# A change to a kernel

A Trainium2 kernel in raw Bass. Each change is traced through the code before it is run; then its result is given, and at the end why.

## The inputs

From the reference program:

~~~python
kernel_name = 'mk_recurrent_d2_jaxref_r8_09fd78'
~~~

The reference program's inputs, by name, type and shape:

~~~text
L0_attn_x: float32 [8, 256, 256]
L0_attn_Wq: float32 [256, 256]
L0_attn_Wk: float32 [256, 64]
L0_attn_Wv: float32 [256, 64]
L0_attn_Wo: float32 [256, 256]
L0_ffn_norm_w: float32 [256]
L0_ffn_gate_w: float32 [16, 256]
L0_ffn_gate_b: float32 [16]
L0_ffn_w1: float32 [16, 512, 256]
L0_ffn_b1: float32 [16, 512]
L0_ffn_w2: float32 [16, 256, 256]
L0_ffn_b2: float32 [16, 256]
L1_attn_wq: float32 [256, 256]
L1_attn_wk: float32 [256, 256]
L1_attn_wv: float32 [256, 256]
L1_attn_wo: float32 [256, 256]
L1_ffn_wq_gate: int32 [704, 256]
L1_ffn_s_gate: float32 [704]
L1_ffn_wq_up: int32 [704, 256]
L1_ffn_s_up: float32 [704]
L1_ffn_wq_down: int32 [256, 704]
L1_ffn_s_down: float32 [256]
~~~

## The kernel

This version passes the check below. Parts that the changes do not touch are left out, as marked.

~~~python
from contextlib import ExitStack
import numpy as np
import concourse.bass as bass
from concourse import mybir
ALU = mybir.AluOpType
ACT = mybir.ActivationFunctionType
AX = mybir.AxisListType
F32 = mybir.dt.float32
F32R = mybir.dt.float32r
BF16 = mybir.dt.bfloat16
I32 = mybir.dt.int32
U32 = mybir.dt.uint32
P = 128
B, T, D = 8, 256, 256
QT = T // P
KC = D // P
NT = B * QT
H0, G0, HD0 = 32, 8, 8
H1, HD1 = 16, 16
E, TOPK, I = 16, 4, 256
BLOCKS = NT * TOPK + E - 1
BPB = 12
HID = 704
HC = (HID + P - 1) // P
ROWS = [min(P, HID - c * P) for c in range(HC)]
EPS = 1e-5
BIG = float(2.0 ** 100)
ALPHA, LIMIT = 1.702, 7.0
NOT_A_LOGIT = -3.0e38
CHOSEN = 3.0e38
def build(nc, a, out):
    tokens = nc.dram_tensor("expert_tokens", [BLOCKS * P, 1], U32).ap()
    t_rows = nc.dram_tensor("normed_rows", [NT * P, D], F32).ap()
    y_rows = nc.dram_tensor("expert_rows", [BLOCKS * P, D], F32).ap()
    s_rows = nc.dram_tensor("attention_rows", [(NT + QT) * P, D], F32).ap()
    with ExitStack() as ctx:
        def sb(name, shape, dt=F32):
            return ctx.enter_context(nc.sbuf_tensor(name, shape, dt))
# ... lines 39 to 41 left out
        m["ident"] = sb("ident", [P, P])
# ... lines 43 to 48 left out
        m["block_expert"] = sb("block_expert", [1, BLOCKS], I32)
# ... lines 50 to 55 left out
        m["bank"] = [ctx.enter_context(nc.psum_tensor(f"bank{i}", [P, 512], F32)) for i in range(8)]
# ... lines 57 to 59 left out
def sems(nc, ctx, names):
    return {n: ctx.enter_context(nc.semaphore(n)) for n in names}
class Chain:
    def __init__(self, eng, sem, base=0):
        self.eng, self.sem, self.base, self.n = eng, sem, base, 0
    def then(self, ins):
        self.n += 1
        ins.then_inc(self.sem, 1)
        return ins
    def wait(self):
        self.eng.wait_ge(self.sem, self.base + self.n)
    def link(self, ins):
        self.then(ins)
        self.wait()
RSQRT_STEPS = 14
def rsqrt(nc, c, v, y, w):
    c.link(nc.vector.tensor_single_scalar(w.bitcast(I32), v.bitcast(I32), 1, ALU.logical_shift_right))
    c.link(nc.vector.tensor_scalar(y.bitcast(I32), w.bitcast(I32), -1.0, float(0x5F3759DF), ALU.mult, ALU.add))
    for _ in range(4):
        c.link(nc.vector.tensor_tensor(w, y, y, ALU.mult))
        c.link(nc.vector.scalar_tensor_tensor(out=w, in0=w, scalar=-0.5, in1=v, op0=ALU.mult, op1=ALU.mult))
        c.link(nc.vector.scalar_tensor_tensor(out=y, in0=w, scalar=1.5, in1=y, op0=ALU.add, op1=ALU.mult))
def route(nc, a, m, tokens, t_rows):
    x, mr, bank = m["x"], m["mean_rstd"], m["bank"]
    CH = 4
    with ExitStack() as ctx:
        def sb(name, shape, dt=F32):
            return ctx.enter_context(nc.sbuf_tensor(name, shape, dt))
# ... lines 88 to 120 left out
        before = sb("before", [P, P], BF16)
# ... lines 122 to 164 left out
        def _(pool):
            pool.memset(zeros[:], 0).then_inc(s["pool_set"], 1)
# ... lines 167 to 188 left out
        def _(act):
            with act.Fori(0, B) as b:
                act.wait_ge(s["t_turned"], 1 + b + 1)
                act.activation(tT[:].rearrange("p k t -> p (k t)"), bank[0][:], ACT.Copy).then_inc(s["t_cols"], 1)
            act.wait_ge(s["exp_in"], 1)
            act.activation(ex[:], ex[:], ACT.Exp).then_inc(s["exp_out"], 1)
# ... lines 195 to 282 left out
            c.link(dve.tensor_scalar(m["block_expert"][:], exp_n[:], float(E - 1), None, ALU.min))
CONSTS = 13
def weave(attention, other, steps):
    tick, attending, beside = 0, True, True
    while attending or beside:
        if attending:
            attending = next(attention, "end") != "end"
        for _ in range(steps.get(tick, 0) if attending else 1):
            beside = beside and next(other, "end") != "end"
        tick += 1
def batches(eng, batch):
    batch(0, 0, 0, 0)
    with eng.Fori(1, B - 1) as b:
        batch(b, b * BPB - BPB, b * (BPB // 2) - BPB // 2, BPB)
    done = (B - 2) * BPB
    batch(B - 1, done, done // 2, BLOCKS - done)
def layer0(nc, a, m, tokens, t_rows, y_rows, s_rows):
    x, mr, bank = m["x"], m["mean_rstd"], m["bank"]
    S, C, MISC, HB, TB, YB = bank[0:2], bank[2:4], bank[4], bank[5], bank[6], bank[7]
    HJ = H0 // 4
    QKV = D + 2 * G0 * HD0
    ROT = D + G0 * HD0
    ROW_FILLS, KEY_FILLS = 3 * HJ, 3 * G0
    EXPERTS_AT = {1: 1, 2: 3, 3: 4, 33: 4, 66: 1, 67: 2, 68: 2, 69: 2,
                  **{t: 1 for t in range(10, 33, 2)}, **{t: 1 for t in range(35, 66, 2)}}
    with ExitStack() as ctx:
        def sb(name, shape, dt=F32):
            return ctx.enter_context(nc.sbuf_tensor(name, shape, dt))
# ... lines 311 to 317 left out
        gathered = [s["gathered_even"], s["gathered_odd"]]
# ... lines 319 to 328 left out
        qT = sb("qT", [P, HJ, T], F32R)
# ... lines 330 to 342 left out
        rows_in = sb("rows_in", [P, 2, D])
        rows_no = sb("rows_no", [P, 2], U32)
        carrier = sb("carrier0", [P, 2])
        rowsT = sb("rowsT", [P, KC * P])
        gate = sb("gate", [P, I])
        lin = sb("lin", [P, I])
        tanh = sb("tanh", [P, I])
        actd = sb("actd", [P, I])
        actT = sb("actT", [P, KC * P])
# ... lines 352 to 356 left out
        def _(sp):
# ... lines 358 to 367 left out
                sp.dma_start(w2[:, k, :], a["w2"][k * P:(k + 1) * P, :]).then_inc(s["experts_in"], 16)
            def batch(b, first, pairs, blocks):
                def attention():
                    for _ in range(34):
                        yield
                    for g in range(G0):
                        sp.wait_ge(s["key_scores"], 1 + KEY_FILLS * b + 3 * max(g - 1, 0))
                        if g == 0:
                            sp.wait_ge(s["max_rows"], 1 + 2 * b + 2)
                        sp.dma_start(m["shift"][0:1, g % 2, :, :].bitcast(F32),
                                     nmaxT[4 * g:4 * g + 4, :].bitcast(F32)).then_inc(shift_in[g % 2], 16)
                        for _ in range(4):
                            yield
                    for _ in range(5):
                        yield
                    sp.wait_ge(s["s_made"], 1 + b + 1)
                    sp.dma_start(s_rows.rearrange("(n p) d -> p n d", p=P)[:, bass.ds(b * QT, QT), :],
                                 s_sb[:]).then_inc(s["s_stored"], 16)
                    yield
                def experts():
                    for k in range(blocks + 1 if blocks else 0):
                        yield
                        if k < blocks:
                            yield
                        if k >= 1:
                            yield
                            sp.wait_ge(s["y_made"], 1 + first + k)
                            sp.dma_start(y_rows[bass.ds((first + k - 1) * P, P), :], y[:]).then_inc(s["y_stored"], 16)
                            yield
                weave(attention(), experts(), EXPERTS_AT)
# ... lines 398 to 403 left out
        def _(pool):
            def gather(n, u):
                nc.gpsimd.tensor_copy(rows_no[:, u:u + 1], m["block_tokens"][:, bass.ds(n, 1)]).then_inc(s["picked"], 1)
                pool.wait_ge(s["picked"], 1 + 2 * n + 2)
                nc.gpsimd.tensor_tensor(carrier[:, 1:2], carrier[:, 0:1], carrier[:, 0:1], ALU.add).then_inc(s["picked"], 1)
                nc.gpsimd.indirect_dma_start(rows_in[:, u, :], None, t_rows,
                                             bass.IndirectOffsetOnAxis(rows_no[:, u:u + 1], 0)).then_inc(gathered[u], 16)
            pool.memset(carrier[:], 0.0).then_inc(s["picked"], 1)
            pool.wait_ge(s["picked"], 1 + 1)
# ... lines 413 to 420 left out
            gather(1, 1)
            def batch(first, pairs, blocks, ahead):
                for k in range(blocks):
                    if k + 2 < blocks + ahead:
                        pool.wait_ge(s["rows_turned"], 1 + (first + k) + 1)
                        pool.wait_ge(gathered[k % 2], 16 * (pairs + k // 2 + 1))
                        gather(first + k + 2, k % 2)
            with pool.Fori(0, B - 2) as b:
                batch(b * BPB, b * (BPB // 2), BPB, 2)
            done = (B - 2) * BPB
            batch(done, done // 2, BLOCKS - done, 0)
            pool.wait_ge(gathered[0], 16 * ((BLOCKS + 1) // 2))
            pool.wait_ge(gathered[1], 16 * (BLOCKS // 2))
        @block.tensor
        def _(pe):
            pe.wait_ge(s["weights_in"], 16 * 4)
            def batch(b, first, pairs, blocks):
                def attention():
# ... lines 439 to 457 left out
                    for f in range(4):
                        if f == 0:
                            pe.wait_ge(s["stacked"], 1 + 2 * b + 2)
                        if f >= 2:
                            pe.wait_ge(s["q_cols"], 1 + 4 * b + f - 1)
                        for c in range(2):
                            for i in range(QT):
                                ins = pe.transpose(S[f % 2][:, (c * QT + i) * P:(c * QT + i + 1) * P],
                                                   qs[:, i, (2 * f + c) * P:(2 * f + c + 1) * P], m["ident"][:])
                        ins.then_inc(s["q_turned"], 1)
                        yield
# ... lines 469 to 475 left out
                    pe.wait_ge(s["k_cols"], 1 + 4 * b + 4)
                    pe.wait_ge(s["q_cols"], 1 + 4 * b + 4)
                    for f in range(ROW_FILLS):
                        hj, u = f // 3, f % 3
                        if f >= 2:
                            pe.wait_ge(s["row_max"], 1 + ROW_FILLS * b + f - 1)
                        o = S[f % 2]
                        if u == 0:
                            pe.matmul(o[:], qT[:, hj, 0:P], kT[:, hj // 4, :, 0:P], start=True, stop=False)
                            ins = pe.matmul(o[:], m["ident_bf"][:], m["row_mask"][:].unsqueeze(1).broadcast_to([P, 4, P]),
                                            start=False, stop=True)
# ... lines 487 to 491 left out
                        yield
                    pe.wait_ge(s["row_max"], 1 + ROW_FILLS * b + ROW_FILLS)
                    for i in range(QT):
                        ins = pe.transpose(MISC[0:H0, i * P:(i + 1) * P], nmax[:, i, :], m["ident"][:])
                    ins.then_inc(s["max_turned"], 1)
                    yield
                    def context(g):
                        h, o = g // 4, 32 * (g % 4)
                        pe.wait_ge(s["probs"], 1 + KEY_FILLS * b + 3 * g + 3)
                        if g == 4:
                            pe.wait_ge(s["ctx_out"], 1 + 4 * b + 2)
                        pe.matmul(C[0][o:o + 32, :], v[:, 0, g, :], p0[:, g % 2, :, 0:P], start=True, stop=True)
                        pe.matmul(C[1][o:o + 32, :], v[:, 0, g, :], p0[:, g % 2, :, P:T], start=True, stop=False)
                        pe.matmul(C[1][o:o + 32, :], v[:, 1, g, :], p1[:, g % 2, :, :],
                                  start=False, stop=True).then_inc(s["ctx_psum"], 1)
                    def turn_context(n):
                        pe.wait_ge(s["ctx_out"], 1 + 4 * b + 2 * (n // 2) + 2)
                        if n == 0:
                            pe.wait_ge(s["max_rows"], 1 + 2 * b + 2)
                        else:
                            pe.wait_ge(s["ctx_norm"], 1 + 4 * b + n)
                        for j in range(4):
                            ins = pe.transpose(MISC[:, j * P:(j + 1) * P], ctx_sb[:, n % 2, j * P:(j + 1) * P], m["ident"][:])
                        ins.then_inc(s["ctx_turned"], 1)
                    for g in range(G0):
                        pe.wait_ge(shift_in[g % 2], 1 + 16 * (G0 // 2 * b + g // 2 + 1))
                        for u in range(3):
                            f = 3 * g + u
# ... lines 520 to 554 left out
                    if blocks == 0:
                        pe.wait_ge(s["tokens_f"], 1)
                        pe.transpose(TB[:, 0:BLOCKS], back_f[:], m["ident"][0:BLOCKS, 0:BLOCKS]).then_inc(s["tokens_turned"], 1)
                    yield
                def experts():
                    for k in range(blocks + 1 if blocks else 0):
                        n = first + k
                        if k < blocks:
                            pe.wait_ge(gathered[k % 2], 16 * (pairs + k // 2 + 1))
                            pe.wait_ge(s["act_cols"], 1 + n - 1 if k >= 1 else 1 + n)
                            for c in range(KC):
                                ins = pe.transpose(TB[:, c * P:(c + 1) * P], rows_in[:, k % 2, c * P:(c + 1) * P], m["ident"][:])
                            ins.then_inc(s["rows_turned"], 1)
                        yield
                        if k < blocks:
                            if k == 0:
                                pe.wait_ge(s["experts_in"], 64)
                            expert[k % 2] = pe.value_load(m["block_expert"][0:1, bass.ds(n, 1)], min_val=0, max_val=E - 1)
                            e = expert[k % 2]
                            pe.wait_ge(s["rows_cols"], 1 + n + 1)
                            pe.wait_ge(s["lin_in"], 1 + n)
                            pe.matmul(HB[:], pick[:, bass.ds(e * P, P)], bias[:, 0:2 * I], start=True, stop=False)
                            for c in range(KC):
                                ins = pe.matmul(HB[:], rowsT[:, c * P:(c + 1) * P], w1[:, c, bass.ds(e * 2 * I, 2 * I)],
                                                start=False, stop=(c == KC - 1))
                            ins.then_inc(s["hidden"], 1)
                            yield
                        if k >= 1:
                            e = expert[(k - 1) % 2]
                            pe.wait_ge(s["acted"], 1 + n)
                            for c in range(KC):
                                ins = pe.transpose(TB[:, c * P:(c + 1) * P], actd[:, c * P:(c + 1) * P], m["ident"][:])
                            ins.then_inc(s["act_turned"], 1)
                            yield
                            pe.wait_ge(s["act_cols"], 1 + n)
                            pe.wait_ge(s["y_made"], 1 + n - 1)
                            pe.matmul(YB[:, 0:D], pick[:, bass.ds(e * P, P)], bias[:, 2 * I:], start=True, stop=False)
                            for c in range(KC):
                                ins = pe.matmul(YB[:, 0:D], actT[:, c * P:(c + 1) * P], w2[:, c, bass.ds(e * D, D)],
                                                start=False, stop=(c == KC - 1))
                            ins.then_inc(s["y_psum"], 1)
                            yield
# ... lines 597 to 600 left out
        def _(act):
            def batch(b, first, pairs, blocks):
                def attention():
                    yield
                    act.wait_ge(s["xn_turned"], 1 + b + 1)
                    act.activation(xnT[:].rearrange("p k t -> p (k t)"), MISC[:], ACT.Copy).then_inc(s["xn_cols"], 1)
                    yield
                    yield
                    yield
                    for f in range(4):
                        act.wait_ge(s["q_turned"], 1 + 4 * b + f + 1)
                        act.activation(qT[:, 2 * f:2 * f + 2, :].rearrange("p c t -> p (c t)"), S[f % 2][:],
                                       ACT.Copy).then_inc(s["q_cols"], 1)
                        yield
                    for _ in range(1 + ROW_FILLS + 1):
                        yield
                    for g in range(G0):
                        for u in range(3):
                            f = 3 * g + u
                            act.wait_ge(s["key_scores"], 1 + KEY_FILLS * b + f + 1)
                            if u == 0 and g >= 2:
                                act.wait_ge(s["ctx_psum"], 1 + G0 * b + g - 1)
                            if u < 2:
                                dst = p0[:, g % 2, 2 * u:2 * u + 2, :].rearrange("p j q -> p (j q)")
                            else:
                                dst = p1[:, g % 2, :, :].rearrange("p j q -> p (j q)")
                            act.activation(dst, S[f % 2][:], ACT.Exp, scale=float(HD0) ** -0.5).then_inc(s["probs"], 1)
                            yield
                        if g == 4:
                            evacuate(0)
                        yield
                    evacuate(1)
                    yield
                    yield
                    yield
                    act.wait_ge(s["s_psum"], 1 + b + 1)
                    act.wait_ge(s["s_stored"], 1 + 16 * b)
                    act.activation(s_sb[:].rearrange("p i d -> p (i d)"), MISC[:], ACT.Copy).then_inc(s["s_made"], 1)
                    yield
                def evacuate(h):
                    act.wait_ge(s["ctx_psum"], 1 + G0 * b + 4 * h + 4)
                    act.wait_ge(s["ctx_turned"], 1 + 4 * b + 2 * h)
                    for i in range(QT):
                        act.activation(ctx_sb[:, i, :], C[i][:], ACT.Copy).then_inc(s["ctx_out"], 1)
                def experts():
                    for k in range(blocks + 1 if blocks else 0):
                        n = first + k
                        if k < blocks:
                            act.wait_ge(s["rows_turned"], 1 + n + 1)
                            act.wait_ge(s["hidden"], 1 + n)
                            act.activation(rowsT[:], TB[:, 0:KC * P], ACT.Copy).then_inc(s["rows_cols"], 1)
                        yield
                        if k < blocks:
                            act.wait_ge(s["gate_in"], 1 + n + 1)
                            act.wait_ge(s["mid"], 1 + n)
                            act.activation(tanh[:], gate[:], ACT.Tanh, scale=ALPHA / 2).then_inc(s["tanh_done"], 1)
                            yield
                        if k >= 1:
                            act.wait_ge(s["act_turned"], 1 + n)
                            act.wait_ge(s["y_psum"], 1 + n - 1)
                            act.activation(actT[:], TB[:, 0:KC * P], ACT.Copy).then_inc(s["act_cols"], 1)
                            yield
                            act.wait_ge(s["y_psum"], 1 + n)
                            act.wait_ge(s["y_stored"], 1 + 16 * (n - 1))
                            act.activation(y[:], YB[:, 0:D], ACT.Copy).then_inc(s["y_made"], 1)
                            yield
                weave(attention(), experts(), EXPERTS_AT)
            batches(act, batch)
        @block.vector
        def _(dve):
            V = nc.vector
# ... lines 672 to 676 left out
            def split_bias():
                dve.wait_ge(s["weights_in"], 16 * 4)
                b12, left, half = w2[:, 0, 0:768], w2[:, 0, 768:1536], w2[:, 0, 1536:1920].bitcast(BF16)
                V.tensor_copy(bias[:], b12).then_inc(s["parts"], 1)
                dve.wait_ge(s["parts"], 4)
                V.tensor_tensor(left, b12, bias[:], ALU.subtract).then_inc(s["bias_steps"], 1)
                dve.wait_ge(s["bias_steps"], 1)
                V.tensor_copy(half, left).then_inc(s["bias_steps"], 1)
                dve.wait_ge(s["bias_steps"], 2)
                V.tensor_copy(bias[32:64, :], half[32:64, :]).then_inc(s["parts"], 1)
                V.tensor_tensor(bias[64:96, :], left[64:96, :], half[64:96, :], ALU.subtract).then_inc(s["parts"], 1)
            STEPS = 5 * QT + 4
            def batch(b, first, pairs, blocks):
                c = Chain(dve, s["norm_steps"], 1 + b * STEPS)
                def rotate(i):
                    dve.wait_ge(s["qkv_psum"], 1 + QT * b + i + 1)
                    if i == 0:
                        dve.wait_ge(s["ctx_psum"], 1 + G0 * b)
                    V.tensor_copy(v[:, i, :, 0:HD0],
                                  C[i][:, ROT:QKV].rearrange("p (g d) -> p g d", d=HD0)).then_inc(s["v_made"], 1)
# ... lines 697 to 716 left out
                def normalise(n):
                    h, i = n // 2, n % 2
                    dve.wait_ge(s["ctx_turned"], 1 + 4 * b + n + 1)
                    o = MISC[:].rearrange("p (j g r) -> p j g r", j=4, g=4)
                    c.link(V.reciprocal(rec[:], o[:, :, :, HD0]))
                    dst = cx[:, i, h * P:(h + 1) * P].rearrange("p (g j d) -> p j g d", g=4, j=4)
                    V.tensor_tensor(dst, o[:, :, :, 0:HD0], rec[:].unsqueeze(3).broadcast_to([P, 4, 4, HD0]),
                                    ALU.mult).then_inc(s["ctx_norm"], 1)
                first_batch = blocks == 0
                def attention():
                    dve.wait_ge(s["xn_turned"], 1 + b)
                    for i in range(QT):
                        n = b * QT + i
                        V.tensor_scalar(xn[:, i, :], x[:, bass.ds(n, 1), :].rearrange("p o d -> p (o d)"),
                                        mr[:, 0, bass.ds(n, 1)], mr[:, 1, bass.ds(n, 1)],
                                        ALU.subtract, ALU.mult).then_inc(s["xn_made"], 1)
                    yield
                    yield
                    rotate(0)
                    yield
                    rotate(1)
                    if first_batch:
                        split_bias()
                    yield
                    for _ in range(4):
                        yield
                    dve.wait_ge(s["k_turned"], 1 + b + 1)
                    for g in range(4):
                        r = slice(32 * g, 32 * g + 32)
                        V.tensor_copy(kT[r, :, g, :], MISC[r, :].rearrange("p (h t) -> p h t", h=2)).then_inc(s["k_cols"], 1)
                    yield
                    for f in range(ROW_FILLS):
                        hj, u = f // 3, f % 3
                        h, j = hj // 4, hj % 4
                        o = S[f % 2]
                        dve.wait_ge(s["row_scores"], 1 + ROW_FILLS * b + f + 1)
                        heads = nmax[:].rearrange("p i (h g j) -> p i h g j", h=2, g=4)
                        if u == 0:
                            dst, src = heads[:, 0, h, :, j], o[:].rearrange("p (g t) -> p g t", g=4)
                        else:
                            dst, src = heads[:, 1, h, 2 * u - 2:2 * u, j], o[:].rearrange("p (g t) -> p g t", g=2)
                        V.tensor_reduce(dst, src, AX.X, ALU.max, negate=True).then_inc(s["row_max"], 1)
                        yield
                    dve.wait_ge(s["max_turned"], 1 + b + 1)
                    for u in range(2):
                        dve.wait_ge(shift_in[u], 1 + 16 * (G0 // 2) * b)
                    V.tensor_copy(nmaxT[:, 0:T], MISC[0:H0, 0:T]).then_inc(s["max_rows"], 1)
                    V.tensor_copy(nmaxT[:, T:], MISC[0:H0, P:T]).then_inc(s["max_rows"], 1)
                    yield
                    for g in range(G0):
                        for _ in range(3):
                            yield
                        if g == 5:
                            normalise(0)
                        if g == 6:
                            normalise(1)
                        yield
                    yield
                    normalise(2)
                    yield
                    normalise(3)
                    yield
                    if first_batch:
                        dve.wait_ge(s["tokens_back"], 16)
                        V.tensor_copy(back_f[:], back[:]).then_inc(s["tokens_f"], 1)
                        dve.wait_ge(s["tokens_turned"], 1)
                        V.tensor_copy(m["block_tokens"][:], TB[:, 0:BLOCKS]).then_inc(s["blocks_known"], 1)
                    yield
                def experts():
                    for k in range(blocks + 1 if blocks else 0):
                        n = first + k
                        if k >= 1:
                            dve.wait_ge(s["tanh_done"], 1 + n)
                            dve.wait_ge(s["act_turned"], 1 + n - 1)
                            V.scalar_tensor_tensor(out=actd[:], in0=tanh[:], scalar=1.0, in1=gate[:],
                                                   op0=ALU.add, op1=ALU.mult).then_inc(s["mid"], 1)
                            dve.wait_ge(s["mid"], 1 + n)
                            V.tensor_tensor(actd[:], actd[:], lin[:], ALU.mult).then_inc(s["acted"], 1)
                        yield
                        if k < blocks:
                            dve.wait_ge(s["hidden"], 1 + n + 1)
                            dve.wait_ge(s["acted"], 1 + n)
                            V.tensor_scalar(gate[:], HB[:, 0:I], LIMIT, None, ALU.min).then_inc(s["gate_in"], 1)
                            V.tensor_scalar(lin[:], HB[:, I:2 * I], LIMIT, -LIMIT, ALU.min, ALU.max).then_inc(s["lin_in"], 1)
                            dve.wait_ge(s["lin_in"], 1 + n + 1)
                            V.tensor_scalar(lin[:], lin[:], 1.0, 0.5, ALU.add, ALU.mult).then_inc(s["lin_scaled"], 1)
                            dve.wait_ge(s["lin_scaled"], 1 + n + 1)
                            yield
                        if k >= 1:
                            yield
                            yield
                weave(attention(), experts(), EXPERTS_AT)
                assert c.n == STEPS, c.n
            batches(dve, batch)
def layer1(nc, a, m, y_rows, s_rows, out):
    x, mr, bank = m["x"], m["mean_rstd"], m["bank"]
    S, C, MISC, HB, TB, YB = bank[0:2], bank[2:4], bank[4], bank[5], bank[6], bank[7]
    PAIRS, GROUPS = H1 // 2, H1 // 4
    HEAD_AT = 20
    FFN_AT = {4: 1, 5: 1, 6: 1, 12: 1, 18: 1, 24: 1, 26: 1, 27: 1, 38: 1}
    ROW_FILLS, KEY_FILLS = GROUPS + PAIRS, 3 * GROUPS
    CHOICES = QT * TOPK
    with ExitStack() as ctx:
        def sb(name, shape, dt=F32):
            return ctx.enter_context(nc.sbuf_tensor(name, shape, dt))
# ... lines 822 to 853 left out
        qT = sb("qT1", [P, PAIRS, T], F32R)
# ... lines 855 to 873 left out
        def _(sp):
# ... lines 875 to 895 left out
            def next_rows(b):
                sp.wait_ge(s["x_made"], 1 + QT * b + QT)
                sp.dma_start(s0[:], sv[:, bass.ds(b * QT + QT, QT), :]).then_inc(s["s_in"], 16)
            def batch(b, last):
                def attention():
                    for t in range(27):
                        if t == HEAD_AT + 2 and not last:
                            next_rows(b + 1)
                        yield
                    for g in range(GROUPS):
                        sp.wait_ge(s["key_scores1"], 1 + KEY_FILLS * b + 3 * max(g - 1, 0))
                        if g == 0:
                            sp.wait_ge(s["max_rows1"], 1 + 2 * b + 2)
                        sp.dma_start(m["shift"][0:1, g % 2, :, :].bitcast(F32),
                                     nmaxT[4 * g:4 * g + 4, :].bitcast(F32)).then_inc(shift_in[g % 2], 16)
                        for _ in range(4):
                            yield
                    for _ in range(5):
                        yield
                    sp.wait_ge(s["out_made"], 1 + QT * b + QT)
                    sp.dma_start(ov[:, bass.ds(b * QT, QT), :], dout[:]).then_inc(s["stored"], 16)
                    yield
                for _ in attention():
                    pass
# ... lines 920 to 926 left out
        def _(pool):
            pool.memset(ready[:], 0.0).then_inc(s["picked1"], 1)
            pool.wait_ge(s["picked1"], 1 + 1)
            with pool.Fori(0, B) as b:
# ... lines 931 to 935 left out
                for c in range(CHOICES):
                    nc.gpsimd.indirect_dma_start(rows[:, c, :], None, y_rows,
                                                 bass.IndirectOffsetOnAxis(rows_no[:, c:c + 1], 0)).then_inc(s["rows_in1"], 16)
                pool.wait_ge(s["rows_in1"], 16 * CHOICES * (b + 1))
        @block.tensor
        def _(pe):
            pe.wait_ge(s["attn_in"], 32)
            pe.wait_ge(s["prep"], 9)
            def batch(b, last):
                def attention():
# ... lines 946 to 971 left out
                    for f_ in range(8):
# ... lines 973 to 980 left out
                        for c in range(2):
                            for i in range(QT):
                                j = 2 * (f_ % 4) + c
                                ins = pe.transpose(S[f_ % 2][:, (c * QT + i) * P:(c * QT + i + 1) * P],
                                                   src[:, i, j * P:(j + 1) * P], m["ident"][:])
                        ins.then_inc(s["q_turned1" if f_ < 4 else "k_turned1"], 1)
                        yield
                    pe.wait_ge(s["k_low"], 1 + 4 * b + 4)
                    pe.wait_ge(s["k_high"], 1 + 4 * b + 4)
                    for f_ in range(ROW_FILLS):
                        if f_ >= 2:
                            pe.wait_ge(s["row_max1"], 1 + ROW_FILLS * b + f_ - 1)
                        o = S[f_ % 2]
                        if f_ < GROUPS:
# ... lines 995 to 1005 left out
                        yield
                    pe.wait_ge(s["row_max1"], 1 + ROW_FILLS * b + ROW_FILLS)
                    pe.wait_ge(s["v_cols"], 1 + b + 1)
                    for i in range(QT):
# ... lines 1010 to 1012 left out
                    def context(g):
                        pe.wait_ge(s["probs1"], 1 + KEY_FILLS * b + 3 * g + 3)
                        if g >= 2:
                            pe.wait_ge(s["ctx_out1"], 1 + GROUPS * b + g - 1)
                        for j in range(4):
                            o, h = C[g % 2][32 * j:32 * j + 32, :], 4 * g + j
                            pe.matmul(o[:, 0:T], v[:, 0, h, :], p0[:, g % 2, j, :], start=True, stop=False)
                            ins = pe.matmul(o[:, P:T], v[:, 1, h, :], p1[:, g % 2, j, :], start=False, stop=True)
                        ins.then_inc(s["ctx_psum1"], 1)
                    def turn_context(g):
                        pe.wait_ge(s["ctx_out1"], 1 + GROUPS * b + g + 1)
                        if g == 0:
                            pe.wait_ge(s["max_rows1"], 1 + 2 * b + 2)
                        else:
                            pe.wait_ge(s["ctx_norm1"], 1 + GROUPS * b + g)
                        for i in range(QT):
                            ins = pe.transpose(MISC[:, i * P:(i + 1) * P], ctx_sb[:, g % 2, i * P:(i + 1) * P], m["ident"][:])
                        ins.then_inc(s["ctx_turned1"], 1)
# ... lines 1031 to 1106 left out
        def _(act):
            def head(b):
                for i in range(QT):
                    act.wait_ge(s["f_made"], 1 + QT * b + i + 1)
                    act.activation(ft[:, i, :], f[:, i, :], ACT.Tanh, scale=0.5).then_inc(s["f_tanh"], 1)
            def batch(b, last):
                def attention():
                    yield
                    yield
                    act.wait_ge(s["xn_turned1"], 1 + b + 1)
                    act.activation(xnT[:].rearrange("p k t -> p (k t)"), MISC[:], ACT.Copy).then_inc(s["xn_cols1"], 1)
                    yield
                    act.wait_ge(s["v_psum"], 1 + b + 1)
                    act.activation(v[:, :, :, 0:HD1], MISC[:].rearrange("p (i h d) -> p i h d", i=QT, d=HD1),
                                   ACT.Copy).then_inc(s["v_cols"], 1)
                    yield
                    yield
                    yield
                    for f_ in range(4):
                        act.wait_ge(s["q_turned1"], 1 + 4 * b + f_ + 1)
                        act.activation(qT[:, 2 * f_:2 * f_ + 2, :].rearrange("p c t -> p (c t)"), S[f_ % 2][:],
                                       ACT.Copy).then_inc(s["q_cols1"], 1)
                        yield
                    for f_ in range(4):
                        act.wait_ge(s["k_turned1"], 1 + 4 * b + f_ + 1)
                        act.activation(kT[0:64, 2 * f_:2 * f_ + 2, 0, :], S[f_ % 2][0:64, :].rearrange("p (c t) -> p c t", c=2),
                                       ACT.Copy).then_inc(s["k_low"], 1)
                        yield
                    for t in range(14, 14 + ROW_FILLS + 1):
                        if t == HEAD_AT and not last:
                            head(b + 1)
                        yield
                    def evacuate(g):
                        act.wait_ge(s["ctx_psum1"], 1 + GROUPS * b + g + 1)
                        act.wait_ge(s["ctx_turned1"], 1 + GROUPS * b + max(g - 1, 0))
                        act.activation(ctx_sb[:, g % 2, :], C[g % 2][:, 0:T], ACT.Copy).then_inc(s["ctx_out1"], 1)
                    for g in range(GROUPS):
                        for u in range(3):
                            f_ = 3 * g + u
                            act.wait_ge(s["key_scores1"], 1 + KEY_FILLS * b + f_ + 1)
                            if u == 0 and g >= 2:
                                act.wait_ge(s["ctx_psum1"], 1 + GROUPS * b + g - 1)
                            dst = (p0[:, g % 2, 2 * u:2 * u + 2, :] if u < 2 else p1[:, g % 2, :, :])
                            act.activation(dst.rearrange("p j q -> p (j q)"), S[f_ % 2][:], ACT.Exp,
                                           scale=float(HD1) ** -0.5).then_inc(s["probs1"], 1)
                            yield
                        if g >= 1:
                            evacuate(g - 1)
                        yield
                    evacuate(GROUPS - 1)
                    yield
                    yield
                    act.wait_ge(s["cx_turned"], 1 + b + 1)
                    act.activation(cxT[:].rearrange("p k t -> p (k t)"), MISC[:], ACT.Copy).then_inc(s["cx_cols"], 1)
                    yield
                    act.wait_ge(s["s_psum1"], 1 + b + 1)
                    act.wait_ge(s["out_mid"], 1 + 2 * QT * b)
                    act.activation(s1[:].rearrange("p i d -> p (i d)"), MISC[:], ACT.Copy).then_inc(s["s_made1"], 1)
                    yield
                    for i in range(QT):
                        act.wait_ge(s["down_made"], 1 + QT * b + i + 1)
                        act.activation(dtanh[:, i, :], down[:, i, :], ACT.Tanh, scale=0.5).then_inc(s["out_tanh"], 1)
                    yield
                def feed_forward():
                    for c in range(HC):
                        r = ROWS[c]
                        if c == 0:
                            act.wait_ge(s["prep"], 9)
                        act.wait_ge(s["hid_psum"], 1 + HC * b + c + 1)
                        act.wait_ge(s["hid_mid"], 1 + HC * b + c)
                        act.activation(htanh[0:r, :], HB[0:r, 0:T], ACT.Tanh,
                                       scale=s_gate[0:r, c:c + 1]).then_inc(s["hid_tanh"], 1)
                        yield
                    yield
# ... lines 1181 to 1186 left out
        def _(dve):
            V = nc.vector
# ... lines 1189 to 1210 left out
            BASE = 2
            HEAD = QT * (TOPK + 2 + 2) + 3 + RSQRT_STEPS
            STEPS = 2 * QT + GROUPS
# ... lines 1214 to 1261 left out
            def batch(b, last):
                c = Chain(dve, s["steps1"], 1 + b * STEPS + BASE)
                xs = [x[:, bass.ds(b * QT + i, 1), :].rearrange("p o d -> p (o d)") for i in range(QT)]
                def normalise(g):
                    dve.wait_ge(s["ctx_turned1"], 1 + GROUPS * b + g + 1)
                    o = MISC[:, 0:T].rearrange("p (i j r) -> p i j r", i=QT, j=4)
                    c.link(V.reciprocal(rec[:], o[:, :, :, HD1]))
                    V.tensor_tensor(cx[:, :, 64 * g:64 * g + 64].rearrange("p i (j d) -> p i j d", j=4), o[:, :, :, 0:HD1],
                                    rec[:].unsqueeze(3).broadcast_to([P, QT, 4, HD1]), ALU.mult).then_inc(s["ctx_norm1"], 1)
                def attention():
# ... lines 1272 to 1294 left out
                    for f_ in range(ROW_FILLS):
                        dve.wait_ge(s["row_scores1"], 1 + ROW_FILLS * b + f_ + 1)
                        o = S[f_ % 2]
                        if f_ < GROUPS:
# ... lines 1299 to 1412 left out
def kernel(**inputs):
# ... lines 1414 to 1417 left out
    for name, v in {**layout(inputs), **constants()}.items():
        v = np.ascontiguousarray(v)
        arrays[f"in_{name}"] = v
        a[name] = nc.dram_tensor(f"in_{name}", v.shape, mybir.dt.from_np(v.dtype), kind="ExternalInput").ap()
    out = nc.dram_tensor("out_x", [B, T, D], F32, kind="ExternalOutput").ap()
# ... lines 1423 to 1426 left out
~~~

## The check

Each version is built for the chip and then run in the instruction-level simulator with its race detector on. The run must end, and the outputs must be finite and agree with the reference within bounds. A version can fail by a data race, a semaphore race, a deadlock, NaN or inf, wrong values, a read of memory that it has not written, or a refusal by the build. The simulator fills memory that was never written with NaN and refuses most reads of bytes that still belong to an earlier tile. The race detector takes semaphore waits and drains, with what follows from them, as order. Queue order serves between TensorE's matmuls and transposes, except in the row-tile case below; on another engine it does not order a compute instruction's write after an earlier compute instruction's read, whatever the distance. It also counts as data races, when nothing orders them, two engines on one PSUM bank and 32-partition quadrant, reads included; two matmuls from different row tiles of one tiling mode into one bank and quadrant; and two Pool instructions in which different Q7 cores both read or both write the same 16 partitions, the cores being counted from each operand's start partition. A wait on an engine's compute instruction covers its earlier compute instructions. Most reads of SBUF or PSUM bytes last written under another tensor's name are refused, padding included.

## Change 1, to the kernel above

~~~diff
--- before.py
+++ after.py
@@ -299,6 +299,7 @@
 def layer0(nc, a, m, tokens, t_rows, y_rows, s_rows):
     x, mr, bank = m["x"], m["mean_rstd"], m["bank"]
     S, C, MISC, HB, TB, YB = bank[0:2], bank[2:4], bank[4], bank[5], bank[6], bank[7]
+    RING = bank[0:4]
     HJ = H0 // 4
     QKV = D + 2 * G0 * HD0
     ROT = D + G0 * HD0
@@ -368,29 +369,38 @@
                 sp.dma_start(w2[:, k, :], a["w2"][k * P:(k + 1) * P, :]).then_inc(s["experts_in"], 16)
             def batch(b, first, pairs, blocks):
                 def attention():
-                    for _ in range(34):
-                        yield
-                    for g in range(G0):
+                    def send_shift(g):
                         sp.wait_ge(s["key_scores"], 1 + KEY_FILLS * b + 3 * max(g - 1, 0))
                         if g == 0:
                             sp.wait_ge(s["max_rows"], 1 + 2 * b + 2)
                         sp.dma_start(m["shift"][0:1, g % 2, :, :].bitcast(F32),
                                      nmaxT[4 * g:4 * g + 4, :].bitcast(F32)).then_inc(shift_in[g % 2], 16)
+                    for _ in range(33):
+                        yield
+                    send_shift(0)
+                    send_shift(1)
+                    yield
+                    for g in range(G0):
+                        if 1 <= g < G0 - 1:
+                            send_shift(g + 1)
                         for _ in range(4):
                             yield
-                    for _ in range(5):
+                    for _ in range(4):
                         yield
                     sp.wait_ge(s["s_made"], 1 + b + 1)
                     sp.dma_start(s_rows.rearrange("(n p) d -> p n d", p=P)[:, bass.ds(b * QT, QT), :],
                                  s_sb[:]).then_inc(s["s_stored"], 16)
                     yield
                 def experts():
+                    yield
                     for k in range(blocks + 1 if blocks else 0):
-                        yield
                         if k < blocks:
                             yield
                         if k >= 1:
                             yield
+                        if k < blocks:
+                            yield
+                        if k >= 1:
                             sp.wait_ge(s["y_made"], 1 + first + k)
                             sp.dma_start(y_rows[bass.ds((first + k - 1) * P, P), :], y[:]).then_inc(s["y_stored"], 16)
                             yield
@@ -458,11 +468,9 @@
                     for f in range(4):
                         if f == 0:
                             pe.wait_ge(s["stacked"], 1 + 2 * b + 2)
-                        if f >= 2:
-                            pe.wait_ge(s["q_cols"], 1 + 4 * b + f - 1)
                         for c in range(2):
                             for i in range(QT):
-                                ins = pe.transpose(S[f % 2][:, (c * QT + i) * P:(c * QT + i + 1) * P],
+                                ins = pe.transpose(RING[f][:, (c * QT + i) * P:(c * QT + i + 1) * P],
                                                    qs[:, i, (2 * f + c) * P:(2 * f + c + 1) * P], m["ident"][:])
                         ins.then_inc(s["q_turned"], 1)
                         yield
@@ -477,9 +485,9 @@
                     pe.wait_ge(s["q_cols"], 1 + 4 * b + 4)
                     for f in range(ROW_FILLS):
                         hj, u = f // 3, f % 3
-                        if f >= 2:
-                            pe.wait_ge(s["row_max"], 1 + ROW_FILLS * b + f - 1)
-                        o = S[f % 2]
+                        if f >= 4:
+                            pe.wait_ge(s["row_max"], 1 + ROW_FILLS * b + f - 3)
+                        o = RING[f % 4]
                         if u == 0:
                             pe.matmul(o[:], qT[:, hj, 0:P], kT[:, hj // 4, :, 0:P], start=True, stop=False)
                             ins = pe.matmul(o[:], m["ident_bf"][:], m["row_mask"][:].unsqueeze(1).broadcast_to([P, 4, P]),
@@ -557,20 +565,23 @@
                         pe.transpose(TB[:, 0:BLOCKS], back_f[:], m["ident"][0:BLOCKS, 0:BLOCKS]).then_inc(s["tokens_turned"], 1)
                     yield
                 def experts():
+                    def turn_rows(k):
+                        n = first + k
+                        pe.wait_ge(gathered[k % 2], 16 * (pairs + k // 2 + 1))
+                        pe.wait_ge(s["rows_cols"], 1 + n)
+                        for c in range(KC):
+                            ins = pe.transpose(TB[:, c * P:(c + 1) * P], rows_in[:, k % 2, c * P:(c + 1) * P], m["ident"][:])
+                        ins.then_inc(s["rows_turned"], 1)
+                    if blocks:
+                        turn_rows(0)
+                    yield
                     for k in range(blocks + 1 if blocks else 0):
                         n = first + k
                         if k < blocks:
-                            pe.wait_ge(gathered[k % 2], 16 * (pairs + k // 2 + 1))
-                            pe.wait_ge(s["act_cols"], 1 + n - 1 if k >= 1 else 1 + n)
-                            for c in range(KC):
-                                ins = pe.transpose(TB[:, c * P:(c + 1) * P], rows_in[:, k % 2, c * P:(c + 1) * P], m["ident"][:])
-                            ins.then_inc(s["rows_turned"], 1)
-                        yield
-                        if k < blocks:
                             if k == 0:
                                 pe.wait_ge(s["experts_in"], 64)
-                            expert[k % 2] = pe.value_load(m["block_expert"][0:1, bass.ds(n, 1)], min_val=0, max_val=E - 1)
-                            e = expert[k % 2]
+                            e = pe.value_load(m["block_expert"][0:1, bass.ds(n, 1)], min_val=0, max_val=E - 1)
+                            expert[k % 2] = e
                             pe.wait_ge(s["rows_cols"], 1 + n + 1)
                             pe.wait_ge(s["lin_in"], 1 + n)
                             pe.matmul(HB[:], pick[:, bass.ds(e * P, P)], bias[:, 0:2 * I], start=True, stop=False)
@@ -580,12 +591,18 @@
                             ins.then_inc(s["hidden"], 1)
                             yield
                         if k >= 1:
+                            pe.wait_ge(s["acted"], 1 + n)
+                            pe.wait_ge(s["act_cols"], 1 + n - 1)
+                            for c in range(KC):
+                                ins = pe.transpose(TB[:, I + c * P:I + (c + 1) * P], actd[:, c * P:(c + 1) * P], m["ident"][:])
+                            ins.then_inc(s["act_turned"], 1)
+                            yield
+                        if k < blocks:
+                            if k + 1 < blocks:
+                                turn_rows(k + 1)
+                            yield
+                        if k >= 1:
                             e = expert[(k - 1) % 2]
-                            pe.wait_ge(s["acted"], 1 + n)
-                            for c in range(KC):
-                                ins = pe.transpose(TB[:, c * P:(c + 1) * P], actd[:, c * P:(c + 1) * P], m["ident"][:])
-                            ins.then_inc(s["act_turned"], 1)
-                            yield
                             pe.wait_ge(s["act_cols"], 1 + n)
                             pe.wait_ge(s["y_made"], 1 + n - 1)
                             pe.matmul(YB[:, 0:D], pick[:, bass.ds(e * P, P)], bias[:, 2 * I:], start=True, stop=False)
@@ -609,7 +626,7 @@
                     yield
                     for f in range(4):
                         act.wait_ge(s["q_turned"], 1 + 4 * b + f + 1)
-                        act.activation(qT[:, 2 * f:2 * f + 2, :].rearrange("p c t -> p (c t)"), S[f % 2][:],
+                        act.activation(qT[:, 2 * f:2 * f + 2, :].rearrange("p c t -> p (c t)"), RING[f][:],
                                        ACT.Copy).then_inc(s["q_cols"], 1)
                         yield
                     for _ in range(1 + ROW_FILLS + 1):
@@ -643,13 +660,16 @@
                     for i in range(QT):
                         act.activation(ctx_sb[:, i, :], C[i][:], ACT.Copy).then_inc(s["ctx_out"], 1)
                 def experts():
+                    def copy_rows(k):
+                        n = first + k
+                        act.wait_ge(s["rows_turned"], 1 + n + 1)
+                        act.wait_ge(s["hidden"], 1 + n)
+                        act.activation(rowsT[:], TB[:, 0:KC * P], ACT.Copy).then_inc(s["rows_cols"], 1)
+                    if blocks:
+                        copy_rows(0)
+                    yield
                     for k in range(blocks + 1 if blocks else 0):
                         n = first + k
-                        if k < blocks:
-                            act.wait_ge(s["rows_turned"], 1 + n + 1)
-                            act.wait_ge(s["hidden"], 1 + n)
-                            act.activation(rowsT[:], TB[:, 0:KC * P], ACT.Copy).then_inc(s["rows_cols"], 1)
-                        yield
                         if k < blocks:
                             act.wait_ge(s["gate_in"], 1 + n + 1)
                             act.wait_ge(s["mid"], 1 + n)
@@ -658,8 +678,13 @@
                         if k >= 1:
                             act.wait_ge(s["act_turned"], 1 + n)
                             act.wait_ge(s["y_psum"], 1 + n - 1)
-                            act.activation(actT[:], TB[:, 0:KC * P], ACT.Copy).then_inc(s["act_cols"], 1)
-                            yield
+                            act.activation(actT[:], TB[:, I:I + KC * P], ACT.Copy).then_inc(s["act_cols"], 1)
+                            yield
+                        if k < blocks:
+                            if k + 1 < blocks:
+                                copy_rows(k + 1)
+                            yield
+                        if k >= 1:
                             act.wait_ge(s["y_psum"], 1 + n)
                             act.wait_ge(s["y_stored"], 1 + 16 * (n - 1))
                             act.activation(y[:], YB[:, 0:D], ACT.Copy).then_inc(s["y_made"], 1)
@@ -748,7 +773,7 @@
                     for f in range(ROW_FILLS):
                         hj, u = f // 3, f % 3
                         h, j = hj // 4, hj % 4
-                        o = S[f % 2]
+                        o = RING[f % 4]
                         dve.wait_ge(s["row_scores"], 1 + ROW_FILLS * b + f + 1)
                         heads = nmax[:].rearrange("p i (h g j) -> p i h g j", h=2, g=4)
                         if u == 0:
@@ -783,16 +808,9 @@
                         V.tensor_copy(m["block_tokens"][:], TB[:, 0:BLOCKS]).then_inc(s["blocks_known"], 1)
                     yield
                 def experts():
+                    yield
                     for k in range(blocks + 1 if blocks else 0):
                         n = first + k
-                        if k >= 1:
-                            dve.wait_ge(s["tanh_done"], 1 + n)
-                            dve.wait_ge(s["act_turned"], 1 + n - 1)
-                            V.scalar_tensor_tensor(out=actd[:], in0=tanh[:], scalar=1.0, in1=gate[:],
-                                                   op0=ALU.add, op1=ALU.mult).then_inc(s["mid"], 1)
-                            dve.wait_ge(s["mid"], 1 + n)
-                            V.tensor_tensor(actd[:], actd[:], lin[:], ALU.mult).then_inc(s["acted"], 1)
-                        yield
                         if k < blocks:
                             dve.wait_ge(s["hidden"], 1 + n + 1)
                             dve.wait_ge(s["acted"], 1 + n)
@@ -800,10 +818,19 @@
                             V.tensor_scalar(lin[:], HB[:, I:2 * I], LIMIT, -LIMIT, ALU.min, ALU.max).then_inc(s["lin_in"], 1)
                             dve.wait_ge(s["lin_in"], 1 + n + 1)
                             V.tensor_scalar(lin[:], lin[:], 1.0, 0.5, ALU.add, ALU.mult).then_inc(s["lin_scaled"], 1)
+                            yield
+                        if k >= 1:
+                            yield
+                        if k < blocks:
+                            dve.wait_ge(s["tanh_done"], 1 + n + 1)
+                            dve.wait_ge(s["act_turned"], 1 + n)
+                            V.scalar_tensor_tensor(out=actd[:], in0=tanh[:], scalar=1.0, in1=gate[:],
+                                                   op0=ALU.add, op1=ALU.mult).then_inc(s["mid"], 1)
+                            dve.wait_ge(s["mid"], 1 + n + 1)
                             dve.wait_ge(s["lin_scaled"], 1 + n + 1)
+                            V.tensor_tensor(actd[:], actd[:], lin[:], ALU.mult).then_inc(s["acted"], 1)
                             yield
                         if k >= 1:
-                            yield
                             yield
                 weave(attention(), experts(), EXPERTS_AT)
                 assert c.n == STEPS, c.n
~~~

### Trace

1. The diff, hunk by hunk.
 - layer0 head: `RING = bank[0:4]`, an alias over S (banks 0, 1) and C (banks 2, 3).
 - SP attention: `send_shift(g)`; groups 0 and 1 are sent at tick 33, group g+1 at iteration g for g = 1..6; one trailing yield fewer. Touches `m["shift"]`, `nmaxT`, `shift_in`.
 - SP experts: the yields are re-sequenced around the `y_rows` store.
 - PE q transposes: `RING[f]` replaces `S[f % 2]`; the `q_cols` wait for f >= 2 goes.
 - PE row fills: `RING[f % 4]`, with the `row_max` wait from f = 4 at distance 4.
 - PE experts: `turn_rows(k)` is hoisted, its `act_cols` wait becomes `rows_cols`; the actd transposes go to `TB[:, I + ...]` with an added `act_cols` wait.
 - ACT q copy: `RING[f]`.
 - ACT experts: `copy_rows(k)` is hoisted, actT is read from `TB[:, I:I + KC * P]`.
 - DVE reduce: `RING[f % 4]`.
 - DVE experts: the actd block is moved to the same k; the `lin_scaled` wait moves before the multiply.

2. q transposes into C. Do f = 2, 3 overwrite QKV sums still being read? `pe.wait_ge(s["stacked"], 1 + 2 * b + 2)` stands at f == 0. The visible C read in `rotate` is the `V.tensor_copy(v...)`. The rest of `rotate` is left out, including the `stacked` increments; the qs rows it announces are made from C, so the printed lines give no counterevidence. Each of the four fills now has its own bank, so no fill needs an earlier q copy inside the loop. ACT reads the same `RING[f]` after `q_turned` f+1. Nothing here points to a failure.

3. Row fills, ROW_FILLS = 24. f = 0..3 write banks 0..3 after `q_cols` 1 + 4b + 4, which covers all four ACT copies. f = 4 writes bank 0 and waits for `row_max` 1 + 24b + 1, the reduce of f = 0. f = 23 writes bank 3 and waits for count 20, the reduce of f = 19, also bank 3. DVE reads `RING[f % 4]` after `row_scores` f+1. The reader and the next writer of each bank are ordered. Afterwards PE waits for `row_max` 24 before the max transposes, so `context` writing C[0] and C[1] comes after every reduce.

4. Shift DMAs. Does sending group 1 early overwrite shift[1] while it is being read? `send_shift(1)` waits for `key_scores` 1 + 24b, all of the previous batch's fills. It follows `send_shift(0)` on the SP sequencer, whose `max_rows` 1 + 2b + 2 covers nmaxT. Group 2 waits for 24b + 3, after PE consumed shift[0]; group 7 waits for 24b + 18, groups 0..5. Two DMAs on one `shift_in` semaphore do not overlap: group g+2 leaves only after group g's scores, which waited for its full 16. The s_rows store now comes at tick 70, while ACT makes s_sb at tick 69 (34 + 32 + 3). No circular wait appears.

5. Expert steps. Call them: 0 (rows of block 0), A (hidden, gate, tanh), B (turn of actd for k-1), C (rows of k+1, actd of k), D (y of k-1). Every engine yields 1 + 2 + 11·4 + 2 = 49 times for 12 blocks, so the steps are aligned. `EXPERTS_AT` runs 1 step at tick 1, 3 at tick 2 (A0, C0, A1), and 4 at tick 3 (B1, C1, D1, A2).

6. DVE experts. With block n: A waits for `hidden` 1 + n + 1 and `acted` 1 + n, so gate and lin are overwritten after the multiply of n-1. C waits for `tanh_done` 1 + n + 1, which ACT raised after `gate_in` 1 + n + 1. C also waits for `act_turned` 1 + n, the PE reads of the previous actd, raised in step B of this k. The multiply waits for `mid` and `lin_scaled` 1 + n + 1. ACT's tanh overwrite waits for `mid` 1 + n. At k = 0 the counts refer to the preceding batch's last block, in batch 1 to the initial 1. These orders hold, and none waits on a later step.

7. TB, bank 6, rows half 0:256 against actd half 256:512. I = 256 and KC * P = 256, so both lie in one 2 KiB bank on all four quadrants. The halves share no bytes, but the check counts two engines on one bank and quadrant as a race, reads included. The Trainium skill's PSUM page says likewise that disjoint columns of a bank still collide. Both directions therefore need an order.

8. First direction: PE's B writes TB[:, 256:] while ACT's `copy_rows` reads TB[:, 0:256]? At k = 1, `copy_rows(1)` runs in C0. PE passes `pe.wait_ge(s["rows_cols"], 1 + n + 1)` in A1 before B1, which covers it. At k = blocks there is no A, but the last `copy_rows` was awaited in A of blocks-1. Ordered on every trip.

9. Second direction: PE's C writes TB[:, 0:256] while ACT's B reads TB[:, 256:]? Take tick 3 of batch 1, k = 1, first = 0, n = 1. PE runs B1: waits for `acted` 2 and `act_cols` 1, transposes actd of block 0 into TB[:, 256:512], and increments `act_turned` to 2. With no attention step in between, PE runs C1, `turn_rows(2)`:
 - `pe.wait_ge(gathered[k % 2], 16 * (pairs + k // 2 + 1))`, gathered[0] >= 32.
 - `pe.wait_ge(s["rows_cols"], 1 + n)` with that function's n = 2, so 3: `copy_rows(1)`, already awaited in A1.
 Then it transposes into TB[:, 0:256].

10. ACT meanwhile, in B1: `act.wait_ge(s["act_turned"], 1 + n)` = 2, then `y_psum` 1 + n - 1 = 1, then reads `TB[:, I:I + KC * P]` and raises `act_cols` to 2. Its read starts only after PE's B1, just when PE moves to C1. Does either C1 wait imply `act_cols` 2? `rows_cols` 3 is raised by an ACT instruction of C0, before B1 on that engine, so it covers nothing later. `gathered[0]` 32 is the gather of block 2, issued by Pool after `rows_turned` 2, which PE raised at step 0; Pool waits on nothing from ACT's B1. So no.

11. Could a later wait close it? PE's next `act_cols` 1 + n is in D, after the C transposes. ACT's own `copy_rows(2)` waits for `rows_turned`, but that comes after its B read in ACT's order and holds back no PE write. The removed line `pe.wait_ge(s["act_cols"], 1 + n - 1 if k >= 1 else 1 + n)` tied row transposes to the previous actT copy, as did D's `act_cols` wait while D still came before them; the new `act_cols` wait in B is one block older (1 + n - 1). The unordered pair recurs wherever B and C run without a covering attention wait.

12. Remaining places. actT overwrite waits for `y_psum` 1 + n - 1, rowsT overwrite for `hidden` 1 + n, rows_in refill for `rows_turned`; all hold. The `value_load` change only renames. `RING` adds no storage.

13. Weighing. The ring banks, shift sends and reordered expert steps show no printed fault, and no deadlock precedes the pair. The unordered pair is PE's `turn_rows(k + 1)` writing bank 6 against ACT's actT copy reading bank 6, met in batch 1 at tick 3 with both made ready by the same `act_turned` moment. The forecast is a PSUM bank race.

Verdict before the run: it fails with a data race (chance of passing: 4 in 100).

### Result

The version failed with a data race.

~~~text
PsumBankConflict: PSUM bank conflict (core 0): Activation READ(bank6) and the earlier PE WRITE(bank6) both use PSUM bank 6, partitions 0-31, and nothing orders them: the earlier instruction is PE instruction #259 and engine Activation is only synchronized with PE instructions through #257.
Prior Instruction I-1700 :  PE Matmult out=[dt.float32@bank6_set+128:[[512, 128], [1, 128]]] in=[dt.float32@ident_set:[[128, 128], [1, 128]], dt.float32@rows_in_set+128:[[512, 128], [1, 128]]] start_tensor_calc=True stop_tensor_calc=True is_transpose=True tile_size=(128, 128) tile_position=(0, 0)  update:S[rows_turned]++1
Current Instruction I-3479 : ACT Activation wait:S[y_psum]>=R[Activation_tmp_3462] out=[dt.float32@actT_set:[[256, 128], [1, 256]]] in=[dt.float32@bank6_set+256:[[512, 128], [1, 256]], 0, 1, 0] func=ActivationFunctionType.Copy  update:S[act_cols]++1
~~~

## Trying a fix

Steps 9 to 11 found this: #259 is the last transpose of `turn_rows(2)`, I-3479 the actT copy, and `act_turned` covers only #257. `turn_rows` must await the preceding `act_cols`, 1 + n - 1 there, or 1 + n at k = 0; waiting there keeps the hoist and both halves.

~~~diff
--- before.py
+++ after.py
@@ -570,4 +570,5 @@
                         pe.wait_ge(gathered[k % 2], 16 * (pairs + k // 2 + 1))
                         pe.wait_ge(s["rows_cols"], 1 + n)
+                        pe.wait_ge(s["act_cols"], 1 + n - 1 if k >= 1 else 1 + n)
                         for c in range(KC):
                             ins = pe.transpose(TB[:, c * P:(c + 1) * P], rows_in[:, k % 2, c * P:(c + 1) * P], m["ident"][:])
~~~

For `turn_rows(2)` the count is 2, which the actT copy of block 0 raises, so bank 6 passes from that read to the next write. That copy needs only PE's B transposes and an earlier `y_psum`, both issued before the wait, so no cycle arises. At a batch start, D has already met the count. The remaining risk is a second fault in the ring banks or shift sends, where left-out lines matter, but batch 0 has probably exercised them. Chance of passing: 88 in 100.

The patched version passed the check.

The run confirms that the added wait cures the bank 6 fault; the patched version was not run on a chip. It gives up overlap between the actT copy and the next row transposes. The `act_cols` wait in B was redundant before the patch too: D of the iteration before, or of the batch before at k = 1, already awaits the same count, and in batch 1 at k = 1 that count is the initial 1. Two slips in the forecast: "needs only" omits the earlier tanh in ACT's queue, which needs `gate_in`; and "D has already met the count" fails for batch 1, where no D has run and the count is the initial 1.

## Why change 1 failed

Two engines on one bank and 32-partition quadrant need an order, reads included; the check's text says so, and the Trainium skill's page on PSUM states it for the chip, disjoint columns included. When the accesses overlap there, it raises `PSUM_COLLISION` and reads mostly return wrong data. Before the change, D's `act_cols` wait came ahead of the next row transposes and ordered the pair, and the `act_cols` wait directly in front of them asked for the same count; the hoist moved the row transposes ahead of D and dropped the second wait. Not run on a chip.

The trace in hindsight. The cause is the right one. Steps 9 to 11 decided it and hold: `rows_cols` 3 comes from an ACT instruction before the actT copy. Recounted for k = 1, n = 1: `act_turned` 2, `rows_cols` 3, `gathered[0]` 32, and 49 yields for 12 blocks; these agree with the code. The message fixes the pair, and its #259, counted through PE's instructions, the iteration: `turn_rows(2)` of batch 1. Step 2 rested on left-out lines of `rotate`, and step 4 partly on unprinted score lines; since the patched version keeps the ring and the early shift sends, its pass clears both in this check.

To carry over. When a change splits one PSUM bank between two uses by columns, or drops a wait between them, check each engine pair on each bank and 32-partition quadrant in both directions, not per column range.
